# A change to a kernel

A Trainium2 kernel in raw Bass. Each change is traced through the code before it is run; then its result is given, and at the end why.

## The inputs

The reference program's inputs, by name, type and shape:

~~~text
x: float32 [16, 56, 128]
ctx_1024: float32 [16, 1500, 128]
fside_SxS2_0: float32 [56, 1500]
L0_attn_Wq: float32 [128, 128]
L0_attn_Wk: float32 [128, 128]
L0_attn_Wv: float32 [128, 128]
L0_attn_Wo: float32 [128, 128]
L0_xattn_W_q: float32 [128, 1024]
L0_xattn_W_k: float32 [128, 1024]
L0_xattn_W_v: float32 [128, 1024]
L0_xattn_W_out: float32 [1024, 128]
L0_xattn_b_out: float32 [128]
L0_ffn_gate_w: float32 [128, 8]
L0_ffn_w1: float32 [8, 128, 512]
L0_ffn_w2: float32 [8, 512, 128]
L1_attn_wq_c: float32 [128]
L1_attn_wq_b: float32 [128]
L1_attn_wk_c: float32 [128]
L1_attn_wk_b: float32 [128]
L1_attn_wv_c: float32 [128]
L1_attn_wv_b: float32 [128]
L1_attn_wo_c: float32 [128]
L1_attn_wo_b: float32 [128]
L1_xattn_W_q: float32 [128, 128]
L1_xattn_b_q: float32 [128]
L1_xattn_W_k: float32 [128, 128]
L1_xattn_b_k: float32 [128]
L1_xattn_W_v: float32 [128, 128]
L1_xattn_b_v: float32 [128]
L1_xattn_W_o: float32 [128, 128]
L1_xattn_b_o: float32 [128]
L1_ffn_Wg: float32 [128, 8]
L1_ffn_bg: float32 [8]
L1_ffn_Wt: float32 [128, 1]
L1_ffn_bt: float32 [1]
L1_ffn_W1: float32 [8, 128, 512]
L1_ffn_b1: float32 [8, 512]
L1_ffn_W2: float32 [8, 512, 128]
L1_ffn_b2: float32 [8, 128]
~~~

## The kernel

This version passes the check below. Parts that the changes do not touch are left out, as marked.

~~~python
import math
import numpy as np
import concourse.bass as bass
from concourse import mybir
from contextlib import ExitStack
B, S, D = 16, 56, 128
NTOK = B * S
HALF = NTOK // 2
HB = B // 2
NH = 16
HQ = NH * S
NT = HQ // 128
HD = D // NH
XD = 64
S2 = 1500
KC = 125
NC = S2 // KC
KB = 500
NKB = S2 // KB
E = 8
FF = 512
NF = FF // 128
CAP = 2 * S // E
EPS = 1e-5
THRESHOLD = 0.125
TROWS = (128, 2 * S)
GROUPS = ((4, 3), (4, 4))
GA = 4
QUAD = 4 * HD
WCOLS = E + 1
HL_COLS = 4 * S2 + 4 * HQ + 2 * NC * 128 + 6 * 512 + S2 + HQ
CONST_LOADS = 6
SA_LOADS, XA_LOADS, FFN_LOADS = 12, 9, 6 + B
def decoder_kernel(nc, t, out):
    fp32, fp32r = mybir.dt.float32, mybir.dt.float32r
    ALU, ACT, AX = mybir.AluOpType, mybir.ActivationFunctionType, mybir.AxisListType.X
    ctx = ExitStack()
    with ctx:
        def sb(name, shape, dt=fp32):
            return ctx.enter_context(nc.sbuf_tensor(name, shape, dt))
        def sem(name):
            return ctx.enter_context(nc.semaphore(name))
        ident = sb("ident", [128, 128])
        ones = sb("ones", [128, 128])
# ... lines 45 to 48 left out
        expert_mask = sb("expert_mask", [128, E])
# ... lines 50 to 61 left out
        b1 = sb("b1", [128, 2, E * NF])
        b2 = sb("b2", [128, D])
        X = sb("X", [128, NTOK])
        QO = sb("QO", [128, B, HQ])
# ... lines 66 to 76 left out
        HL = sb("HL", [128, HL_COLS], fp32r)
        hl_taken = [0]
        def halved(rows, cols):
            at = hl_taken[0]
            hl_taken[0] += cols
            assert hl_taken[0] <= HL_COLS, hl_taken
            return HL[0:rows, at:at + cols]
# ... lines 84 to 86 left out
        bias_rows = halved(128, S2)
        bias_sel = halved(128, HQ)
        w1 = [ctxT[:, i * FF:(i + 1) * FF] for i in range(2)]
        w2 = [ctxV[:, i * NF:(i + 1) * NF, :] for i in range(2)]
        k_now = vo_fold[:, :, :].rearrange("p h c -> p (h c)")[:, 4 * 128:4 * 128 + S2]
        hl_taken = [0]
        kH_flat, kL_flat = halved(128, S2), halved(128, S2)
        k_quad = [[halved(3 * QUAD, S2) for j in range(4)] for i in range(2)]
        q_quad_diag = [halved(3 * QUAD, HQ) for i in range(2)]
        def tile_prob(l, g, j):
            if l == 1 and g == 1 and j == 3:
                return ctxV[:, :, :].rearrange("p c d -> p (c d)")[0:TROWS[l], 0:S2]
            return prob[g][0:TROWS[l], j, :]
        hidden = prob[0][:, :, 0:NTOK]
        QO_flat = QO[:, :, :].rearrange("p b q -> p (b q)")
        taken = [0]
        def carve(rows, cols):
            at = taken[0]
            taken[0] += cols
            assert taken[0] <= B * HQ
            return QO_flat[0:rows, at:at + cols]
# ... lines 108 to 119 left out
        v_flat = carve(S, B * D)
        v_all = v_flat.rearrange("p (b d) -> p b d", b=B)
        v_now = [carve(S, D) for i in range(2)]
        sm_d = [carve(128, NT * S).rearrange("p (j s) -> p j s", j=NT) for i in range(2)]
        sm_p = [carve(128, NT * S + 128 - S) for i in range(2)]
        sm_pT = [carve(S, HQ) for i in range(2)]
        sm_stat = carve(128, 2 * 4 * NT).rearrange("p (i k j) -> p i k j", i=2, k=4)
        taken = [0]
        w_blk = carve(128, NTOK).rearrange("p (b s) -> p b s", b=B)
        w_blk_e = carve(128, 2 * NTOK).rearrange("p (a s) -> p a s", a=2)
        w_cols = carve(128, 2 * NTOK).rearrange("p (a s) -> p a s", a=2)
        gate = carve(S, B * WCOLS).rearrange("p (b e) -> p b e", b=B)
        gate2 = carve(S, B * E).rearrange("p (b e) -> p b e", b=B)
        routed = carve(S, B * E).rearrange("p (b e) -> p b e", b=B)
        gate_stat = carve(S, 4 * B).rearrange("p (k b) -> p k b", k=4)
        gT = carve(128, S)
        work, work2 = carve(128, 64), carve(128, 64)
        top8 = carve(128, 16).rearrange("p (r t) -> p r t", r=2)
        w_be = carve(128, S)
        prob0, prob1 = (prob[g][:, :, :].rearrange("p j n -> p (j n)") for g in range(2))
        XC, SQ, XN = (prob1[:, i * NTOK:(i + 1) * NTOK] for i in range(3))
# ... lines 141 to 143 left out
        PS = ctx.enter_context(nc.psum_tensor("PS", [128, 8, 512], fp32))
        PSF = PS[:, :, :].rearrange("p a b -> p (a b)")
        def two(bank):
            return PS[:, bank:bank + 2, 0:HALF]
        def halves(x):
            return x.rearrange("p (a b) -> p a b", a=2)
        ld_x, ld_const, ld_sa, ld_fold, ld_xa, ld_ffn, ld_bias = (
# ... lines 151 to 153 left out
        x_ready = sem("x_ready")
        ln_mean, ln_centred, ln_squared, ln_var, ln_std, xn_ready = (
            sem(n) for n in ("ln_mean", "ln_centred", "ln_squared", "ln_var", "ln_std", "xn_ready"))
        dve_step = sem("dve_step")
        pool_step = sem("pool_step")
        pool_count = [0]
        names = ("q k v qkv diag wo scores sub exp norm tr vnow trc pv att out").split()
        sa = [{n: sem(f"sa{l}_{n}") for n in names} for l in range(2)]
        fold_mm, fold_ev = sem("fold_mm"), sem("fold_ev")
        bias_split = sem("bias_split")
        names = ("q diag scores mx exp tr trc pv idiag inv invc norm out "
                 "qh trh tra stack kspl vspl kmm kev vmm vev vo wo qp qpa qpd").split()
        xa = [{n: sem(f"xa{l}_{n}") for n in names} for l in range(2)]
        ld_k = [sem(f"ld_k{l}") for l in range(2)]
        ld_v = sem("ld_v")
        names = ("logit gexp gsub gates gtr blk wsel wmm wcols h hact y ymul b2mm").split()
        ff = [{n: sem(f"ff{l}_{n}") for n in names} for l in range(2)]
        ld_w = [[sem(f"ld_w{l}{i}") for i in range(2)] for l in range(2)]
        class Chain:
            def __init__(self):
                self.count = 0
            def link(self, eng, ins):
                ins.then_inc(dve_step, 1)
                self.count = self.count + 1
                eng.wait_ge(dve_step, self.count)
        def norm_tensor(pe, n):
# ... lines 180 to 183 left out
            else:
                pe.wait_ge(x_ready, n)
            for h in range(2):
                mm = nc.tensor.matmul(PS[:, h, 0:HALF], mean_w[:, :], X[:, h * HALF:(h + 1) * HALF],
# ... lines 188 to 194 left out
        def norm_scalar(act, n):
            act.wait_ge(ln_centred, n + 1)
            nc.scalar.activation(SQ[:, :], XC[:, :], ACT.Square).then_inc(ln_squared, 1)
            act.wait_ge(ln_var, n + 1)
            nc.scalar.activation(halves(SQ[:, :]), two(2), ACT.Sqrt, bias=eps[:, 0:1]).then_inc(ln_std, 1)
        def norm_vector(dve, n, chain):
            dve.wait_ge(ln_mean, n + 1)
            nc.vector.tensor_tensor(halves(XC[:, :]), halves(X[:, :]), two(0), ALU.subtract)\
                .then_inc(ln_centred, 1)
            dve.wait_ge(ln_std, n + 1)
            chain.link(dve, nc.vector.reciprocal(SQ[:, :], SQ[:, :]))
            nc.vector.tensor_tensor(XN[:, :], XC[:, :], SQ[:, :], ALU.mult).then_inc(xn_ready, 1)
        def wait_past(eng, signal, b, back):
            if not isinstance(b, int) or b >= back:
                eng.wait_ge(signal, b - (back - 1))
        def live(b):
            return not isinstance(b, int) or 0 <= b < B
        def rounds(eng, step):
            for i in range(4):
                step(i, i % 2)
            with eng.Fori(4, B - 3, 2) as i:
                step(i, 0)
                step(i + 1, 1)
            for i in range(B - 2, B + 2):
                step(i, i % 2)
        def self_tensor(pe, l, n):
            m = sa[l]
            if l == 0:
                pe.wait_ge(ld_sa, 16 * SA_LOADS)
            pe.wait_ge(xn_ready, n + 1)
            for w in range(2):
                for h in range(2):
# ... lines 227 to 234 left out
            def scores(b, p):
                wait_past(pe, m["sub"], b, 2)
                pe.wait_ge(m["diag"], b + 1)
                for j in range(NT):
                    mm = nc.tensor.matmul(PS[:, p, j * S:(j + 1) * S], q_diag[p][:, j * 128:(j + 1) * 128],
                                          k_all[:, bass.ds(b * S, S)], start=True, stop=True)
                mm.then_inc(m["scores"], 1)
            def turn(b, p):
                pe.wait_ge(m["norm"], b + 1)
                base = (2 + 2 * p) * 512
                for j in range(NT):
                    mm = nc.tensor.transpose(PSF[:, base + j * 128:base + (j + 1) * 128],
                                             sm_p[p][:, j * S:j * S + 128], ident[:, :])
                mm.then_inc(m["tr"], 1)
            def await_values(b):
                pe.wait_ge(m["vnow"], b + 1)
                pe.wait_ge(m["trc"], b + 1)
                wait_past(pe, m["att"], b, 2)
            def values(b, p):
                for j in range(4):
                    r = slice(32 * j, 32 * j + 32)
                    mm = nc.tensor.matmul(PS[r, 6 + p, 0:4 * S], v_now[p][:, r],
                                          sm_pT[p][:, j * 4 * S:(j + 1) * 4 * S], start=True, stop=True)
                mm.then_inc(m["pv"], 1)
            scores(0, 0)
            scores(1, 1)
            def step(i, p):
                if live(i + 2):
                    scores(i + 2, p)
                if live(i - 2):
                    await_values(i - 2)
                if live(i - 1):
                    turn(i - 1, 1 - p)
                if live(i - 2):
                    values(i - 2, p)
# ... lines 270 to 276 left out
            mm.then_inc(m["out"], 1)
        def self_gpsimd(pool, l):
            m = sa[l]
            def diagonal(b, p):
                wait_past(pool, m["scores"], b, 2)
                q = q_all[:, bass.ds(b * S, S)].rearrange("p (a q) -> p a q", a=1)
                nc.gpsimd.tensor_tensor(
                    q_diag[p][:, :].rearrange("p (h q) -> p h q", h=NH), q.broadcast_to([128, NH, S]),
                    head_mask[:, :].rearrange("p (h a) -> p h a", a=1).broadcast_to([128, NH, S]),
                    ALU.mult).then_inc(m["diag"], 1)
            pool.wait_ge(m["qkv"], 1)
            diagonal(0, 0)
            diagonal(1, 1)
            pool.wait_ge(ld_sa, 16 * SA_LOADS)
            pool.wait_ge(m["qkv"], 3)
            nc.gpsimd.tensor_tensor(
                wo_quad,
                sa_w[l][:, 3, :].rearrange("p (a o) -> p a o", a=1).broadcast_to([128, 4, 128]),
                quad_mask[:, :].rearrange("p (h a) -> p h a", a=1).broadcast_to([128, 4, 128]),
                ALU.mult).then_inc(m["wo"], 1)
            with pool.Fori(2, B - 1, 2) as i:
                for k in range(2):
                    diagonal(i + k, k)
        def self_scalar(act, l):
            m = sa[l]
            def exps(b, p):
                act.wait_ge(m["sub"], b + 1)
                wait_past(act, m["norm"], b, 2)
                nc.scalar.activation(sm_d[p][:, :, :], sm_d[p][:, :, :], ACT.Exp).then_inc(m["exp"], 1)
            def copy_probs(b, p):
                act.wait_ge(m["tr"], b + 1)
                wait_past(act, m["pv"], b, 2)
                base = (2 + 2 * p) * 512
                nc.scalar.activation(sm_pT[p][:, 0:HQ], PSF[0:S, base:base + HQ], ACT.Copy).then_inc(m["trc"], 1)
            def take_values(b, p):
                wait_past(act, m["pv"], b, 2)
                nc.scalar.activation(v_now[p][:, :], v_flat[:, bass.ds(b * D, D)], ACT.Copy).then_inc(m["vnow"], 1)
            def copy_out(b, p):
                act.wait_ge(m["pv"], b + 1)
                nc.scalar.activation(att[:, bass.ds(b * 4 * S, 4 * S)], PS[:, 6 + p, 0:4 * S], ACT.Copy)\
                    .then_inc(m["att"], 1)
            act.wait_ge(m["qkv"], 3)
            exps(0, 0)
            def step(i, p):
                if live(i + 1):
                    exps(i + 1, 1 - p)
                if live(i - 2):
                    copy_out(i - 2, p)
                if live(i - 1):
                    take_values(i - 1, 1 - p)
                    copy_probs(i - 1, 1 - p)
# ... lines 328 to 359 left out
            def stat(p, k):
                return sm_stat[:, p, k, :]
            def spread(x):
                return x.rearrange("p (j a) -> p j a", a=1).broadcast_to([128, NT, S])
            def centre(b, p):
                dve.wait_ge(m["scores"], b + 1)
                sc = PS[:, p, 0:NT * S].rearrange("p (j k) -> p j k", j=NT)
                chain.link(dve, nc.vector.tensor_reduce(stat(p, 0), sc, AX, ALU.max))
                wait_past(dve, m["norm"], b, 2)
                nc.vector.tensor_tensor(sm_d[p][:, :, :], sc, spread(stat(p, 0)), ALU.subtract)\
                    .then_inc(m["sub"], 1)
            def normalise(b, p):
                dve.wait_ge(m["exp"], b + 1)
                chain.link(dve, nc.vector.tensor_reduce(stat(p, 1), sm_d[p][:, :, :], AX, ALU.add))
                chain.link(dve, nc.vector.reciprocal(stat(p, 2), stat(p, 1)))
                wait_past(dve, m["tr"], b, 2)
                nc.vector.tensor_tensor(sm_p[p][:, 0:NT * S].rearrange("p (j s) -> p j s", j=NT), sm_d[p][:, :, :], spread(stat(p, 2)), ALU.mult)\
                    .then_inc(m["norm"], 1)
            centre(0, 0)
            start = chain.count
            def step(i, p):
                if live(i):
                    chain.count = i * 3 + start
                if live(i + 1):
                    centre(i + 1, 1 - p)
                if live(i):
                    normalise(i, p)
# ... lines 387 to 393 left out
        def fold_tensor(pe):
            pe.wait_ge(ld_fold, 16 * 4)
            for k in range(8):
                odd, r = k // 2 % 2, slice(XD * (k // 2 % 2), XD * (k // 2 % 2) + XD)
                for j in range(4):
                    pair = 4 * (k % 2) + j
                    mm = nc.tensor.matmul(PS[:, k, j * 128:(j + 1) * 128], fold_in[r, 2 * (k // 4), pair, :],
                                          fold_in[r, 2 * (k // 4) + 1, pair, :], start=True, stop=True)
                mm.then_inc(fold_mm, 1)
        def fold_scalar(act):
            for k in range(8):
                act.wait_ge(fold_mm, k + 1)
                dst = (qk_fold, vo_fold)[k // 4][:, :, :].rearrange("p (g a) c -> p a g c", a=2)
                nc.scalar.activation(dst[:, k // 2 % 2, 4 * (k % 2):4 * (k % 2) + 4, :],
                                     PS[:, k, :].rearrange("p (h c) -> p h c", h=4), ACT.Copy,
                                     scale=XD ** -0.5 if k < 4 else 1.0).then_inc(fold_ev, 1)
        def bias_vector(dve, chain):
            f, s = prob0[:, 0:S2], prob0[:, S2:S2 + HQ]
            dve.wait_ge(ld_bias, 48)
            nc.vector.tensor_copy(bias_sel, s)
            chain.link(dve, nc.vector.tensor_copy(bias_rows, f))
            nc.vector.tensor_tensor(bias_rows[64:128, :], f[64:128, :], bias_rows[64:128, :].bitcast(fp32),
                                    ALU.subtract).then_inc(bias_split, 1)
        def by_scalar(g, k):
            return k % 3 == 0 or g == 0 and k % 3 == 2
        def slot_chunks(l, s):
            if s < GA:
                return 1, range(3 * s, 3 * s + 3)
            n = NC // GROUPS[l][1]
            return 0, range(n * (s - GA), n * (s - GA) + n)
        def copied(m, b, g, k):
            mine = [(h, c) for h in range(2) for c in range(NC) if by_scalar(h, c) == by_scalar(g, k)]
            return m["tra" if by_scalar(g, k) else "trc"], len(mine) * b + mine.index((g, k)) + 1
# ... lines 427 to 555 left out
            def products(b, par, g, k, first):
                if k >= 2:
                    product(b, par, g, k - 2)
                elif not first:
                    pb, pp, pg = (b, par, 0) if g else (b - 1, 1 - par, 1)
                    product(pb, pp, pg, NC - 2 + k)
                    if k == 1:
                        sums(pb, pg)
# ... lines 564 to 639 left out
            def once(x):
                o = ones[0:x.shape[0], 0:1]
                if len(x.shape) == 3:
                    o = o.rearrange("p (a b) -> p a b", a=1)
                return o.broadcast_to(list(x.shape))
            def link(ins):
                ins.then_inc(pool_step, 1)
                pool_count[0] = pool_count[0] + 1
                steps[0] += 1
                pool.wait_ge(pool_step, pool_count[0])
            def halve(hi, lo, x, last):
                link(nc.gpsimd.tensor_tensor(hi, x, once(x), ALU.mult))
                nc.gpsimd.tensor_tensor(lo, x, hi.bitcast(fp32), ALU.subtract).then_inc(last, 1)
# ... lines 653 to 690 left out
            def context(b):
                pool.wait_ge(ld_v, (b + 1) * 16)
                for i in range(3):
                    wait_past(pool, m["pv"], 2 * NC * b + 4 * i, 9)
                    c = slice(4 * i, 4 * i + 4)
                    halve(vH[0:KC, c, :], vL[0:KC, c, :], ctxV[0:KC, c, :], m["vspl"])
            def batch(b, par):
                if not (isinstance(b, int) and b == B - 1):
                    queries(b + 1, 1 - par)
                    keys(b + 1, 1 - par)
                if l == 0:
                    context(b)
# ... lines 703 to 719 left out
            def load(b):
                if l == 0:
                    wait_past(sp, m["kspl"], b, 1)
                else:
                    wait_past(sp, m["vmm"], 3 * b, 1)
                sp.dma_start(ctxT[:, :], t["ctx_T"][bass.ds(b, 1), :, :].rearrange("a p n -> (a p) n"))\
                    .then_inc(ld_k[l], 16)
                if l == 0:
                    wait_past(sp, m["vspl"], 3 * b, 1)
                    sp.dma_start(ctxV[0:KC, :, :],
                                 t["ctx_1024"][bass.ds(b, 1), :, :].rearrange("a (c p) d -> (a p) c d", p=KC))\
                        .then_inc(ld_v, 16)
# ... lines 732 to 747 left out
            def keys(b, piece):
                act.wait_ge(m["kmm"], NKB * b + piece + 1)
                if piece == 0:
                    wait_past(act, m["kspl"], NKB * b, 1)
                nc.scalar.activation(k_now[:, piece * KB:(piece + 1) * KB], PS[:, 7, 0:KB], ACT.Identity,
                                     bias=xa_bias[:, 1:2]).then_inc(m["kev"], 1)
# ... lines 754 to 780 left out
            def copy_inv(b, g):
                n = 128 * GROUPS[l][g] if l == 0 else TROWS[l]
                act.wait_ge(m["inv"], 2 * b + g + 1)
                wait_past(act, m["norm"], 2 * b + g, 1)
                nc.scalar.activation(inv_cols[:, 0:n], PS[:, 7, 0:n], ACT.Copy).then_inc(m["invc"], 1)
            def chunk(b, g, k, first):
                if l == 1 and k == 0 and not first:
                    copy_inv(*((b, 0) if g else (b - 1, 1)))
                copy_chunk(b, g, k)
                if l == 0 and k == 1 and not first:
                    copy_inv(*((b, 0) if g else (b - 1, 1)))
# ... lines 792 to 827 left out
        def cross_vector(dve, l, chain):
# ... lines 829 to 838 left out
            else:
                nc.vector.tensor_copy(wq_quad, xa_w[:, 0, :].rearrange("p (j a c) -> p j a c", j=4, a=1)
                                      .broadcast_to([128, 4, 3, QUAD])).then_inc(m["vo"], 1)
                for j in range(4):
                    dve.wait_ge(m["qp"], j + 1)
# ... lines 844 to 846 left out
            def values(b, par, piece):
                dve.wait_ge(m["vmm"], 3 * b + piece + 1)
                if piece == 0:
                    wait_past(dve, m["pv"], 2 * NC * b, 2 * NC + 1)
                nc.vector.tensor_tensor(
                    vals[par][0:KC, 4 * piece:4 * piece + 4, :],
                    PS[0:KC, 7, :].rearrange("p (c d) -> p c d", c=4),
                    xa_bv[0:KC, :].rearrange("p (a d) -> p a d", a=1).broadcast_to([KC, 4, D]),
                    ALU.add).then_inc(m["vev"], 1)
            def maxima(b, s):
                r = slice(0, TROWS[l])
                for j in range(NKB):
                    dve.wait_ge(m["scores"], NKB * (tiles * b + s) + j + 1)
                    ins = nc.vector.tensor_reduce(part_max[r, s % 2, j:j + 1], PS[r, j, 0:KB], AX, ALU.max)
                    if j < NKB - 1:
                        ins.then_inc(dve_step, 1)
                        chain.count = chain.count + 1
                chain.link(dve, ins)
                wait_past(dve, m["exp"], NKB * (tiles * b + s) + NKB - 1, NKB * tiles)
                nc.vector.tensor_reduce(neg_max[r, s:s + 1], part_max[r, s % 2, :], AX, ALU.max, negate=True)\
                    .then_inc(m["mx"], 1)
            def copy_chunk(b, g, k):
                at = 2 * NC * b + NC * g + k
                n = TROWS[l] * GROUPS[l][g]
                if l == 0:
                    dve.wait_ge(m["trh"], at + 1)
                    wait_past(dve, m["pv"], at, 3)
                    nc.vector.tensor_tensor(pL[k % 3][0:KC, 0:n], PS[0:KC, 3 + k % 2, 0:n],
                                            pH[k % 3][0:KC, 0:n].bitcast(fp32), ALU.subtract)\
                        .then_inc(m["trc"], 1)
                elif not by_scalar(g, k):
                    dve.wait_ge(m["tr"], at + 1)
                    wait_past(dve, m["pv"], at, 3)
                    nc.vector.tensor_copy(pT[k % 3][0:KC, 0:n], PS[0:KC, 3 + k % 2, 0:n]).then_inc(m["trc"], 1)
            def reciprocals(b, g):
# ... lines 882 to 887 left out
                nc.vector.tensor_tensor(
# ... lines 889 to 891 left out
                    row_inv[r, c].rearrange("p (j a) -> p j a", a=1).broadcast_to([n, size, n]),
                    ALU.mult).then_inc(m["idiag"], 1)
            def scale_out(b, g):
                dve.wait_ge(m["invc"], 2 * b + g + 1)
                dve.wait_ge(m["pv"], 2 * NC * b + NC * g + NC)
                n = 128 * GROUPS[l][g] if l == 0 else TROWS[l]
                dst = QO_flat[:, bass.ds(b * HQ + g * GA * 128, n)] if l == 0 else \
                    out_q[:, bass.ds(b * 4 * S + g * n, n)]
                nc.vector.tensor_tensor(dst, PS[:, 5 + g, 0:n], inv_cols[:, 0:n], ALU.mult).then_inc(m["norm"], 1)
            def chunk(b, g, k, first):
                copy_chunk(b, g, k)
                if k == 2 and not first:
                    scale_out(*((b, 0) if g else (b - 1, 1)))
                if k == NC - 1:
                    reciprocals(b, g)
            def queries(b, par, part):
                dve.wait_ge(m["qh"], b + 1)
                n = HQ // 2
                c = slice(part * n, part * n + n)
                nc.vector.tensor_tensor(qL[par][:, c], QO_flat[:, bass.ds(b * HQ + part * n, n)],
                                        qH[par][:, c].bitcast(fp32), ALU.subtract).then_inc(m["q"], 1)
            def batch(b, par):
                first = isinstance(b, int) and b == 0
# ... lines 915 to 949 left out
            nc.vector.scalar_tensor_tensor(halves(X[:, :]), two(0), bias, halves(X[:, :]), ALU.add, ALU.add)\
                .then_inc(x_ready, 1)
        def experts_tensor(pe, l, n):
            m = ff[l]
            ng = E if l == 0 else WCOLS
            pe.wait_ge(xn_ready, n + 1)
            if l == 0:
                pe.wait_ge(ld_ffn, 16 * FFN_LOADS)
            for b in range(B):
                mm = nc.tensor.matmul(PS[0:S, 6, b * ng:(b + 1) * ng], XN[:, b * S:(b + 1) * S],
                                      gate_w[l][:, 0:ng], start=True, stop=True)
            mm.then_inc(m["logit"], 1)
            pe.wait_ge(m["gates"], 1)
            nc.tensor.transpose(PS[:, 7, 0:S], routed[:, :, :].rearrange("p b e -> p (b e)"),
                                ident[0:S, 0:S]).then_inc(m["gtr"], 1)
            pe.wait_ge(m["blk"], 1)
            if l == 1:
                for a in range(2):
                    mm = nc.tensor.matmul(PS[:, 4 + a, 0:HALF], b2[:, :],
                                          w_blk[:, a * HB:(a + 1) * HB, :], start=True, stop=True)
                mm.then_inc(m["b2mm"], 1)
            def expert(e, par):
                pe.wait_ge(ld_w[l][par], (e // 2 + 1) * 32 if isinstance(e, int) else (e - par) * 16 + 32)
                for f in range(NF):
                    p = f % 2
                    wait_past(pe, m["hact"], NF * e + f, 2)
                    for a in range(2):
                        mm = nc.tensor.matmul(PS[:, 2 * p + a, 0:HALF], w1[par][:, f * 128:(f + 1) * 128],
                                              XN[:, a * HALF:(a + 1) * HALF], start=True, stop=True)
                    mm.then_inc(m["h"], 1)
                pe.wait_ge(m["wsel"], e + 1)
                wait_past(pe, m["wcols"], e, 1)
                for a in range(2):
                    mm = nc.tensor.matmul(PS[:, 6 + a, 0:HALF], ones[:, :],
                                          w_blk_e[:, par, a * HALF:(a + 1) * HALF], start=True, stop=True)
                mm.then_inc(m["wmm"], 1)
                if isinstance(e, int) and e == 0:
                    if l == 1:
                        pe.wait_ge(m["ymul"], 1)
                else:
                    pe.wait_ge(m["ymul"], e + l)
                for f in range(NF):
                    pe.wait_ge(m["hact"], NF * e + f + 1)
                    for a in range(2):
                        mm = nc.tensor.matmul(PS[:, 4 + a, 0:HALF], w2[par][:, f, :],
                                              hidden[:, f, a * HALF:(a + 1) * HALF],
                                              start=f == 0, stop=f == NF - 1)
                mm.then_inc(m["y"], 1)
            expert(0, 0)
            expert(1, 1)
            with pe.Fori(2, E - 1, 2) as i:
                expert(i, 0)
                expert(i + 1, 1)
        def experts_sync(sp, l):
            m = ff[l]
            def load(e, par):
                wait_past(sp, m["y"], e, 2)
                w1s = t["L0_ffn_w1" if l == 0 else "L1_ffn_W1"]
                w2s = t["L0_ffn_w2" if l == 0 else "L1_ffn_W2"]
                sp.dma_start(w1[par], w1s[bass.ds(e, 1), :, :].rearrange("a c f -> (a c) f"))\
                    .then_inc(ld_w[l][par], 16)
                sp.dma_start(w2[par], w2s[bass.ds(e, 1), :, :].rearrange("a (g p) d -> (a p) g d", p=128))\
                    .then_inc(ld_w[l][par], 16)
            if l == 0:
                sp.wait_ge(xa[0]["kspl"], B)
                sp.wait_ge(xa[0]["vspl"], 3 * B)
            else:
                sp.wait_ge(xa[1]["vmm"], 3 * B)
                sp.wait_ge(x_ready, 5)
            load(0, 0)
            load(1, 1)
            with sp.Fori(2, E - 1, 2) as i:
                load(i, 0)
                load(i + 1, 1)
        def experts_scalar(act, l):
            m = ff[l]
            func = ACT.Gelu if l == 0 else ACT.Gelu_apprx_tanh
            act.wait_ge(m["gsub"], 1)
            ins = nc.scalar.activation(gate[:, :, 0:E], gate[:, :, 0:E], ACT.Exp)
            if l == 1:
                ins = nc.scalar.activation(gate[:, :, E:WCOLS], gate[:, :, E:WCOLS], ACT.Exp, scale=-1.0)
            ins.then_inc(m["gexp"], 1)
            def expert(e, par):
                for f in range(NF):
                    act.wait_ge(m["h"], NF * e + f + 1)
                    if f == 0:
                        wait_past(act, m["y"], e, 1)
                    bias = b1[:, l, bass.ds(e * NF + f, 1)]
                    nc.scalar.activation(halves(hidden[:, f, :]), two(2 * (f % 2)), func, bias=bias)\
                        .then_inc(m["hact"], 1)
                act.wait_ge(m["wmm"], e + 1)
                wait_past(act, m["ymul"], e + l, 2 + l)
                nc.scalar.activation(halves(w_cols[:, par, :]), two(6), ACT.Copy).then_inc(m["wcols"], 1)
            expert(0, 0)
            expert(1, 1)
            with act.Fori(2, E - 1, 2) as i:
                expert(i, 0)
                expert(i + 1, 1)
        def experts_vector(dve, l, chain):
            m = ff[l]
            ng = E if l == 0 else WCOLS
            G = gate[:, :, 0:E]
            def per_batch(x):
                return x.rearrange("p (b a) -> p b a", a=1).broadcast_to([S, B, E])
            st = [gate_stat[:, k, :] for k in range(4)]
            dve.wait_ge(m["logit"], 1)
            logits = PS[0:S, 6, 0:B * ng].rearrange("p (b e) -> p b e", b=B)
            if l == 0:
                chain.link(dve, nc.vector.tensor_copy(G, logits))
            else:
                chain.link(dve, nc.vector.tensor_tensor(
                    gate[:, :, :], logits,
                    gate_b[:, :].rearrange("p (a e) -> p a e", a=1).broadcast_to([S, B, WCOLS]), ALU.add))
            chain.link(dve, nc.vector.tensor_reduce(st[0], G, AX, ALU.max))
            nc.vector.tensor_tensor(G, G, per_batch(st[0]), ALU.subtract).then_inc(m["gsub"], 1)
            dve.wait_ge(m["gexp"], 1)
            chain.link(dve, nc.vector.tensor_reduce(st[1], G, AX, ALU.add))
            chain.link(dve, nc.vector.reciprocal(st[2], st[1]))
            if l == 0:
                nc.vector.tensor_tensor(routed[:, :, :], G, per_batch(st[2]), ALU.mult).then_inc(m["gates"], 1)
            else:
                chain.link(dve, nc.vector.tensor_tensor(gate2[:, :, :], G, per_batch(st[2]), ALU.mult))
# ... lines 1072 to 1082 left out
                nc.vector.tensor_tensor(routed[:, :, :], gate2[:, :, :], per_batch(st[0]), ALU.mult)\
                    .then_inc(m["gates"], 1)
            dve.wait_ge(m["gtr"], 1)
            if l == 0:
                rest = CAP - 8
# ... lines 1088 to 1096 left out
                chain.link(dve, nc.vector.tensor_scalar(work[:, 0:S], work[:, 0:S], -1.0, None, ALU.is_equal))
                chain.link(dve, nc.vector.tensor_tensor(w_be[:, :], gT[:, :], work[:, 0:S], ALU.mult))
            else:
                chain.link(dve, nc.vector.tensor_copy(w_be[:, :], PS[:, 7, 0:S]))
            ins = nc.vector.tensor_tensor(
                w_blk[:, :, :], w_be[:, :].rearrange("p (a s) -> p a s", a=1).broadcast_to([128, B, S]),
                batch_mask[:, :].rearrange("p (b a) -> p b a", a=1).broadcast_to([128, B, S]), ALU.mult)
            ins.then_inc(m["blk"], 1)
            dve.wait_ge(m["blk"], 1)
            def select(e, par):
                wait_past(dve, m["wmm"], e, 2)
                nc.vector.tensor_scalar(w_blk_e[:, par, :], w_blk[:, :, :].rearrange("p b s -> p (b s)"),
                                        expert_mask[:, bass.ds(e, 1)], None, ALU.mult).then_inc(m["wsel"], 1)
            if l == 1:
                dve.wait_ge(m["b2mm"], 1)
                nc.vector.tensor_tensor(halves(X[:, :]), halves(X[:, :]), two(4), ALU.add).then_inc(m["ymul"], 1)
            select(0, 0)
            start = chain.count
            def expert(e, par, final=False):
                if not final:
                    select(e + 1, 1 - par)
                dve.wait_ge(m["y"], e + 1)
                dve.wait_ge(m["wcols"], e + 1)
                ins = nc.vector.tensor_tensor(halves(XC[:, :]), two(4), halves(w_cols[:, par, :]), ALU.mult)
                ins.then_inc(m["ymul"], 1)
                dve.wait_ge(m["ymul"], e + 1 + l)
                ins = nc.vector.tensor_tensor(X[:, :], X[:, :], XC[:, :], ALU.add)
                if final:
                    ins.then_inc(x_ready, 1)
                else:
                    chain.link(dve, ins)
            expert(0, 0)
            with dve.Fori(1, E - 2, 2) as i:
                chain.count = i + start
                expert(i, 1)
                expert(i + 1, 0)
            chain.count = start + E - 1
            expert(E - 1, 1, final=True)
        block = ctx.enter_context(nc.Block())
        @block.sync
        def _(sp):
            sp.dma_start(X[:, :], t["x_T"]).then_inc(ld_x, 16)
            for w, name in enumerate(("xa0_qT", "xa0_kT", "xa0_vT", "L0_xattn_W_out")):
                sp.dma_start(fold_in[:, w, :, :], t[name].rearrange("(g p) c -> p g c", p=128))\
                    .then_inc(ld_fold, 16)
            for w, name in enumerate(("sa0_q", "sa0_k", "sa0_v", "sa0_o")):
                sp.dma_start(sa_w[0][:, w, :], t[name]).then_inc(ld_sa, 16)
            for w, name in enumerate(("sa1_q", "sa1_k", "sa1_v", "sa1_o")):
                sp.dma_start(sa_w[1][:, w, :], t[name]).then_inc(ld_sa, 16)
            sp.wait_ge(consts_set, 2)
            sp.dma_start(prob0[0:S, 0:S2], t["fside_SxS2_0"]).then_inc(ld_bias, 16)
            sp.dma_start(prob0[64:64 + S, 0:S2], t["fside_SxS2_0"]).then_inc(ld_bias, 16)
            sp.dma_start(prob0[:, S2:S2 + HQ], t["bias_sel"]).then_inc(ld_bias, 16)
            cross_sync(sp, 0)
            experts_sync(sp, 0)
            cross_sync(sp, 1)
            experts_sync(sp, 1)
            sp.wait_ge(x_ready, 6)
            sp.dma_start(out, X[:, :]).then_inc(out_done, 16)
            sp.wait_ge(out_done, 16)
        @block.gpsimd
        def _(pool):
            pool.wait_ge(ld_const, 16 * CONST_LOADS)
            self_gpsimd(pool, 0)
            cross_gpsimd(pool, 0)
            self_gpsimd(pool, 1)
            cross_gpsimd(pool, 1)
        @block.scalar
        def _(act):
            act.dma_start(ident[:, :], t["ident"]).then_inc(ld_const, 16)
            act.dma_start(head_mask[:, :], t["head_mask"]).then_inc(ld_const, 16)
            act.dma_start(rope[:, :, :], t["rope"]).then_inc(ld_const, 16)
            act.dma_start(quad_mask[:, :], t["quad_mask"]).then_inc(ld_const, 16)
            act.dma_start(batch_mask[:, :], t["batch_mask"]).then_inc(ld_const, 16)
            act.dma_start(expert_mask[:, :], t["expert_mask"]).then_inc(ld_const, 16)
            act.dma_start(gate_w[0][:, 0:E], t["L0_ffn_gate_w"]).then_inc(ld_ffn, 16)
            act.dma_start(gate_w[1][:, 0:E], t["L1_ffn_Wg"]).then_inc(ld_ffn, 16)
            act.dma_start(gate_w[1][:, E:WCOLS], t["L1_ffn_Wt"]).then_inc(ld_ffn, 16)
            act.dma_start(gate_b[:, 0:E], t["L1_ffn_bg"].broadcast_to([S, E])).then_inc(ld_ffn, 16)
            act.dma_start(gate_b[:, E:WCOLS], t["L1_ffn_bt"].broadcast_to([S, 1])).then_inc(ld_ffn, 16)
            act.dma_start(b1[:, 1, :], t["b1_cols"]).then_inc(ld_ffn, 16)
            for b in range(B):
                act.dma_start(b2[b * E:(b + 1) * E, :], t["L1_ffn_b2"]).then_inc(ld_ffn, 16)
            for w, name in enumerate(("L1_attn_wq_b", "L1_attn_wk_b")):
                act.dma_start(sa_bias[:, w:w + 1], t[name]).then_inc(ld_sa, 16)
            act.dma_start(sa_bias[:, 3:4], t["L1_attn_wo_b"]).then_inc(ld_sa, 16)
            act.dma_start(sa_bv[:, :], t["sa_bv"].broadcast_to([128, D])).then_inc(ld_sa, 16)
            for w, name in enumerate(("xa1_q", "xa1_k", "xa1_v", "xa1_o")):
                act.dma_start(xa_w[:, w, :], t[name]).then_inc(ld_xa, 16)
            act.dma_start(xa_bq[:, :], t["xa_bq"]).then_inc(ld_xa, 16)
            for w, name in ((1, "L1_xattn_b_k"), (3, "L1_xattn_b_o"),
                            (4, "L0_xattn_b_out")):
                act.dma_start(xa_bias[:, w:w + 1], t[name]).then_inc(ld_xa, 16)
            act.dma_start(xa_bv[:, :], t["xa_bv"].broadcast_to([128, D])).then_inc(ld_xa, 16)
            act.wait_ge(consts_set, 1)
            fold_scalar(act)
            norm_scalar(act, 0)
            self_scalar(act, 0)
            norm_scalar(act, 1)
            cross_scalar(act, 0)
            norm_scalar(act, 2)
            act.wait_ge(ld_ffn, 16 * FFN_LOADS)
            experts_scalar(act, 0)
            norm_scalar(act, 3)
            self_scalar(act, 1)
            norm_scalar(act, 4)
            act.wait_ge(ld_xa, 16 * XA_LOADS)
            cross_scalar(act, 1)
            norm_scalar(act, 5)
            experts_scalar(act, 1)
        @block.tensor
        def _(pe):
            pe.wait_ge(ld_const, 16 * CONST_LOADS)
            fold_tensor(pe)
            norm_tensor(pe, 0)
            self_tensor(pe, 0, 0)
            norm_tensor(pe, 1)
            cross_tensor(pe, 0, 1)
            norm_tensor(pe, 2)
            experts_tensor(pe, 0, 2)
            norm_tensor(pe, 3)
            self_tensor(pe, 1, 3)
            norm_tensor(pe, 4)
            cross_tensor(pe, 1, 4)
            norm_tensor(pe, 5)
            experts_tensor(pe, 1, 5)
        @block.vector
        def _(dve):
            chain = Chain()
            nc.vector.memset(b1[:, 0, :], 0.0)
            nc.vector.memset(ones[:, :], 1.0)
            nc.vector.memset(mean_w[:, :], 1.0 / D)
            nc.vector.memset(eps[:, :], EPS).then_inc(consts_set, 1)
            nc.vector.memset(prob[0][:, 0, :], 0.0).then_inc(consts_set, 1)
            dve.wait_ge(ld_x, 16)
            norm_vector(dve, 0, chain)
            dve.wait_ge(ld_sa, 16 * SA_LOADS)
            self_vector(dve, 0, chain)
            bias_vector(dve, chain)
            norm_vector(dve, 1, chain)
            dve.wait_ge(ld_xa, 16 * XA_LOADS)
            cross_vector(dve, 0, chain)
            norm_vector(dve, 2, chain)
            dve.wait_ge(ld_ffn, 16 * FFN_LOADS)
            experts_vector(dve, 0, chain)
            norm_vector(dve, 3, chain)
            self_vector(dve, 1, chain)
            norm_vector(dve, 4, chain)
            cross_vector(dve, 1, chain)
            norm_vector(dve, 5, chain)
            experts_vector(dve, 1, chain)
def kernel(**inputs):
# ... lines 1249 to 1292 left out
    t = {k[3:]: nc.dram_tensor(k, a.shape, mybir.dt.from_np(a.dtype), kind="ExternalInput").ap()
         for k, a in arrays.items()}
    out = nc.dram_tensor("out_0", (D, NTOK), mybir.dt.float32, kind="ExternalOutput").ap()
# ... lines 1296 to 1300 left out
~~~

## The check

Each version is built for the chip and then run in the instruction-level simulator with its race detector on. The run must end, and the outputs must be finite and agree with the reference within bounds. A version can fail by a data race, a semaphore race, a deadlock, NaN or inf, wrong values, a read of memory that it has not written, or a refusal by the build. The simulator fills memory that was never written with NaN and refuses most reads of bytes that still belong to an earlier tile.

## Change 1, to the kernel above

~~~diff
--- before.py
+++ after.py
@@ -93,6 +93,13 @@
         kH_flat, kL_flat = halved(128, S2), halved(128, S2)
         k_quad = [[halved(3 * QUAD, S2) for j in range(4)] for i in range(2)]
         q_quad_diag = [halved(3 * QUAD, HQ) for i in range(2)]
+        hl_taken = [0]
+        xn_hl = [halved(128, NTOK) for i in range(2)]
+        w1_hl = [[halved(128, FF) for h in range(2)] for i in range(2)]
+        w2_hl = [[halved(128, FF) for h in range(2)] for i in range(2)]
+        hid_hl = [halved(128, NF * NTOK) for h in range(2)]
+        w_blk_hl = [halved(128, NTOK) for h in range(2)]
+        mask_cols = [halved(128, 128) for i in range(2)]
         def tile_prob(l, g, j):
             if l == 1 and g == 1 and j == 3:
                 return ctxV[:, :, :].rearrange("p c d -> p (c d)")[0:TROWS[l], 0:S2]
@@ -126,7 +133,6 @@
         sm_stat = carve(128, 2 * 4 * NT).rearrange("p (i k j) -> p i k j", i=2, k=4)
         taken = [0]
         w_blk = carve(128, NTOK).rearrange("p (b s) -> p b s", b=B)
-        w_blk_e = carve(128, 2 * NTOK).rearrange("p (a s) -> p a s", a=2)
         w_cols = carve(128, 2 * NTOK).rearrange("p (a s) -> p a s", a=2)
         gate = carve(S, B * WCOLS).rearrange("p (b e) -> p b e", b=B)
         gate2 = carve(S, B * E).rearrange("p (b e) -> p b e", b=B)
@@ -166,7 +172,7 @@
         xa = [{n: sem(f"xa{l}_{n}") for n in names} for l in range(2)]
         ld_k = [sem(f"ld_k{l}") for l in range(2)]
         ld_v = sem("ld_v")
-        names = ("logit gexp gsub gates gtr blk wsel wmm wcols h hact y ymul b2mm").split()
+        names = ("logit gexp gsub gates gtr blk xsp bsp w1sp w2sp wsel wmm wcols h hact hhi hlo y ymul b2mm").split()
         ff = [{n: sem(f"ff{l}_{n}") for n in names} for l in range(2)]
         ld_w = [[sem(f"ld_w{l}{i}") for i in range(2)] for l in range(2)]
         class Chain:
@@ -968,42 +974,86 @@
                     mm = nc.tensor.matmul(PS[:, 4 + a, 0:HALF], b2[:, :],
                                           w_blk[:, a * HB:(a + 1) * HB, :], start=True, stop=True)
                 mm.then_inc(m["b2mm"], 1)
-            def expert(e, par):
-                pe.wait_ge(ld_w[l][par], (e // 2 + 1) * 32 if isinstance(e, int) else (e - par) * 16 + 32)
-                for f in range(NF):
-                    p = f % 2
-                    wait_past(pe, m["hact"], NF * e + f, 2)
-                    for a in range(2):
-                        mm = nc.tensor.matmul(PS[:, 2 * p + a, 0:HALF], w1[par][:, f * 128:(f + 1) * 128],
-                                              XN[:, a * HALF:(a + 1) * HALF], start=True, stop=True)
-                    mm.then_inc(m["h"], 1)
+            def three_passes(dst, a_hl, b_hl, first, last):
+                nc.tensor.matmul(dst, a_hl[0], b_hl[0], start=first, stop=False)
+                nc.tensor.matmul(dst, a_hl[0], b_hl[1], start=False, stop=False)
+                return nc.tensor.matmul(dst, a_hl[1], b_hl[0], start=False, stop=last)
+            def hidden_product(e, par, f):
+                if f == 0:
+                    pe.wait_ge(m["w1sp"], e + 1)
+                wait_past(pe, m["hact"], NF * e + f, 2)
+                for a in range(2):
+                    mm = three_passes(PS[:, 2 * (f % 2) + a, 0:HALF],
+                                      [w[:, f * 128:(f + 1) * 128] for w in w1_hl[par]],
+                                      [x[:, a * HALF:(a + 1) * HALF] for x in xn_hl], True, True)
+                mm.then_inc(m["h"], 1)
+            def gates_product(e, par):
                 pe.wait_ge(m["wsel"], e + 1)
                 wait_past(pe, m["wcols"], e, 1)
                 for a in range(2):
-                    mm = nc.tensor.matmul(PS[:, 6 + a, 0:HALF], ones[:, :],
-                                          w_blk_e[:, par, a * HALF:(a + 1) * HALF], start=True, stop=True)
+                    for h in range(2):
+                        mm = nc.tensor.matmul(PS[:, 6 + a, 0:HALF], mask_cols[par],
+                                              w_blk_hl[h][:, a * HALF:(a + 1) * HALF], start=h == 0, stop=h == 1)
                 mm.then_inc(m["wmm"], 1)
-                if isinstance(e, int) and e == 0:
-                    if l == 1:
-                        pe.wait_ge(m["ymul"], 1)
-                else:
-                    pe.wait_ge(m["ymul"], e + l)
+            def output_product(e, par, f):
+                if f == 0:
+                    pe.wait_ge(m["w2sp"], e + 1)
+                    if isinstance(e, int) and e == 0:
+                        if l == 1:
+                            pe.wait_ge(m["ymul"], 1)
+                    else:
+                        pe.wait_ge(m["ymul"], e + l)
+                pe.wait_ge(m["hlo"], NF * e + f + 1)
+                for a in range(2):
+                    at = f * NTOK + a * HALF
+                    mm = three_passes(PS[:, 4 + a, 0:HALF],
+                                      [w[:, f * 128:(f + 1) * 128] for w in w2_hl[par]],
+                                      [x[:, at:at + HALF] for x in hid_hl], f == 0, f == NF - 1)
+                mm.then_inc(m["y"], 1)
+            def step(e, par, final=False):
+                gates_product(e, par)
                 for f in range(NF):
-                    pe.wait_ge(m["hact"], NF * e + f + 1)
-                    for a in range(2):
-                        mm = nc.tensor.matmul(PS[:, 4 + a, 0:HALF], w2[par][:, f, :],
-                                              hidden[:, f, a * HALF:(a + 1) * HALF],
-                                              start=f == 0, stop=f == NF - 1)
-                mm.then_inc(m["y"], 1)
-            expert(0, 0)
-            expert(1, 1)
-            with pe.Fori(2, E - 1, 2) as i:
-                expert(i, 0)
-                expert(i + 1, 1)
+                    if not final:
+                        hidden_product(e + 1, 1 - par, f)
+                    output_product(e, par, f)
+            pe.wait_ge(m["xsp"], 1)
+            for f in range(NF):
+                hidden_product(0, 0, f)
+            pe.wait_ge(m["bsp"], 1)
+            step(0, 0)
+            step(1, 1)
+            with pe.Fori(2, E - 3, 2) as i:
+                step(i, 0)
+                step(i + 1, 1)
+            step(E - 2, 0)
+            step(E - 1, 1, final=True)
+        def experts_gpsimd(pool, l):
+            m = ff[l]
+            pool.wait_ge(x_ready, 2 if l == 0 else 5)
+            def halve(hl, x, signal):
+                nc.gpsimd.tensor_tensor(hl[0], x, ones[:, 0:1].broadcast_to([128, FF]), ALU.mult)\
+                    .then_inc(pool_step, 1)
+                pool_count[0] = pool_count[0] + 1
+                pool.wait_ge(pool_step, pool_count[0])
+                nc.gpsimd.tensor_tensor(hl[1], x, hl[0].bitcast(fp32), ALU.subtract).then_inc(signal, 1)
+            def weights(e, par):
+                pool.wait_ge(ld_w[l][par], (e // 2 + 1) * 32 if isinstance(e, int) else (e - par) * 16 + 32)
+                wait_past(pool, m["h"], NF * e, NF + 1)
+                halve(w1_hl[par], w1[par], m["w1sp"])
+                wait_past(pool, m["y"], NF * e, NF + 1)
+                halve(w2_hl[par], w2[par].rearrange("p g d -> p (g d)"), m["w2sp"])
+            weights(0, 0)
+            weights(1, 1)
+            start = pool_count[0]
+            with pool.Fori(2, E - 1, 2) as i:
+                pool_count[0] = (i - 2) * 2 + start
+                weights(i, 0)
+                weights(i + 1, 1)
+            pool_count[0] = start + 2 * (E - 2)
         def experts_sync(sp, l):
             m = ff[l]
             def load(e, par):
-                wait_past(sp, m["y"], e, 2)
+                wait_past(sp, m["w2sp"], e, 2)
                 w1s = t["L0_ffn_w1" if l == 0 else "L1_ffn_W1"]
                 w2s = t["L0_ffn_w2" if l == 0 else "L1_ffn_W2"]
                 sp.dma_start(w1[par], w1s[bass.ds(e, 1), :, :].rearrange("a c f -> (a c) f"))\
@@ -1029,28 +1079,49 @@
             if l == 1:
                 ins = nc.scalar.activation(gate[:, :, E:WCOLS], gate[:, :, E:WCOLS], ACT.Exp, scale=-1.0)
             ins.then_inc(m["gexp"], 1)
-            def expert(e, par):
-                for f in range(NF):
-                    act.wait_ge(m["h"], NF * e + f + 1)
-                    if f == 0:
-                        wait_past(act, m["y"], e, 1)
-                    bias = b1[:, l, bass.ds(e * NF + f, 1)]
-                    nc.scalar.activation(halves(hidden[:, f, :]), two(2 * (f % 2)), func, bias=bias)\
-                        .then_inc(m["hact"], 1)
+            def gelu(e, f):
+                act.wait_ge(m["h"], NF * e + f + 1)
+                wait_past(act, m["hlo"], NF * e + f, NF)
+                bias = b1[:, l, bass.ds(e * NF + f, 1)]
+                nc.scalar.activation(halves(hidden[:, f, :]), two(2 * (f % 2)), func, bias=bias)\
+                    .then_inc(m["hact"], 1)
+            def high(e, f):
+                act.wait_ge(m["hact"], NF * e + f + 1)
+                wait_past(act, m["y"], NF * e + f, NF)
+                nc.scalar.activation(hid_hl[0][:, f * NTOK:(f + 1) * NTOK], hidden[:, f, :], ACT.Copy)\
+                    .then_inc(m["hhi"], 1)
+            def copy_gates(e, par):
                 act.wait_ge(m["wmm"], e + 1)
                 wait_past(act, m["ymul"], e + l, 2 + l)
                 nc.scalar.activation(halves(w_cols[:, par, :]), two(6), ACT.Copy).then_inc(m["wcols"], 1)
-            expert(0, 0)
-            expert(1, 1)
-            with act.Fori(2, E - 1, 2) as i:
-                expert(i, 0)
-                expert(i + 1, 1)
+            def step(e, par, final=False):
+                if not final:
+                    gelu(e + 1, 0)
+                high(e, NF - 1)
+                copy_gates(e, par)
+                if not final:
+                    for f in range(1, NF):
+                        gelu(e + 1, f)
+                        high(e + 1, f - 1)
+            gelu(0, 0)
+            for f in range(1, NF):
+                gelu(0, f)
+                high(0, f - 1)
+            step(0, 0)
+            step(1, 1)
+            with act.Fori(2, E - 3, 2) as i:
+                step(i, 0)
+                step(i + 1, 1)
+            step(E - 2, 0)
+            step(E - 1, 1, final=True)
         def experts_vector(dve, l, chain):
             m = ff[l]
             ng = E if l == 0 else WCOLS
             G = gate[:, :, 0:E]
             def per_batch(x):
                 return x.rearrange("p (b a) -> p b a", a=1).broadcast_to([S, B, E])
+            chain.link(dve, nc.vector.tensor_copy(xn_hl[0], XN[:, :]))
+            nc.vector.tensor_tensor(xn_hl[1], XN[:, :], xn_hl[0].bitcast(fp32), ALU.subtract).then_inc(m["xsp"], 1)
             st = [gate_stat[:, k, :] for k in range(4)]
             dve.wait_ge(m["logit"], 1)
             logits = PS[0:S, 6, 0:B * ng].rearrange("p (b e) -> p b e", b=B)
@@ -1103,19 +1174,31 @@
                 batch_mask[:, :].rearrange("p (b a) -> p b a", a=1).broadcast_to([128, B, S]), ALU.mult)
             ins.then_inc(m["blk"], 1)
             dve.wait_ge(m["blk"], 1)
+            flat = w_blk[:, :, :].rearrange("p b s -> p (b s)")
+            chain.link(dve, nc.vector.tensor_copy(w_blk_hl[0], flat))
+            nc.vector.tensor_tensor(w_blk_hl[1], flat, w_blk_hl[0].bitcast(fp32), ALU.subtract)\
+                .then_inc(m["bsp"], 1)
             def select(e, par):
                 wait_past(dve, m["wmm"], e, 2)
-                nc.vector.tensor_scalar(w_blk_e[:, par, :], w_blk[:, :, :].rearrange("p b s -> p (b s)"),
-                                        expert_mask[:, bass.ds(e, 1)], None, ALU.mult).then_inc(m["wsel"], 1)
+                nc.vector.tensor_copy(mask_cols[par], expert_mask[:, bass.ds(e, 1)].broadcast_to([128, 128]))\
+                    .then_inc(m["wsel"], 1)
+            def low(e, f):
+                dve.wait_ge(m["hhi"], NF * e + f + 1)
+                at = slice(f * NTOK, (f + 1) * NTOK)
+                nc.vector.tensor_tensor(hid_hl[1][:, at], hidden[:, f, :], hid_hl[0][:, at].bitcast(fp32),
+                                        ALU.subtract).then_inc(m["hlo"], 1)
             if l == 1:
                 dve.wait_ge(m["b2mm"], 1)
                 nc.vector.tensor_tensor(halves(X[:, :]), halves(X[:, :]), two(4), ALU.add).then_inc(m["ymul"], 1)
             select(0, 0)
             start = chain.count
-            def expert(e, par, final=False):
+            def step(e, par, final=False):
+                low(e, NF - 1)
                 if not final:
                     select(e + 1, 1 - par)
-                dve.wait_ge(m["y"], e + 1)
+                    for f in range(NF - 1):
+                        low(e + 1, f)
+                dve.wait_ge(m["y"], NF * e + NF)
                 dve.wait_ge(m["wcols"], e + 1)
                 ins = nc.vector.tensor_tensor(halves(XC[:, :]), two(4), halves(w_cols[:, par, :]), ALU.mult)
                 ins.then_inc(m["ymul"], 1)
@@ -1125,13 +1208,15 @@
                     ins.then_inc(x_ready, 1)
                 else:
                     chain.link(dve, ins)
-            expert(0, 0)
+            for f in range(NF - 1):
+                low(0, f)
+            step(0, 0)
             with dve.Fori(1, E - 2, 2) as i:
                 chain.count = i + start
-                expert(i, 1)
-                expert(i + 1, 0)
+                step(i, 1)
+                step(i + 1, 0)
             chain.count = start + E - 1
-            expert(E - 1, 1, final=True)
+            step(E - 1, 1, final=True)
         block = ctx.enter_context(nc.Block())
         @block.sync
         def _(sp):
@@ -1159,8 +1244,10 @@
             pool.wait_ge(ld_const, 16 * CONST_LOADS)
             self_gpsimd(pool, 0)
             cross_gpsimd(pool, 0)
+            experts_gpsimd(pool, 0)
             self_gpsimd(pool, 1)
             cross_gpsimd(pool, 1)
+            experts_gpsimd(pool, 1)
         @block.scalar
         def _(act):
             act.dma_start(ident[:, :], t["ident"]).then_inc(ld_const, 16)
~~~

### Trace

1. The hunks in order.
   - HL region: `hl_taken` restarts and carves `xn_hl`, `w1_hl`, `w2_hl`, `hid_hl`, `w_blk_hl`, `mask_cols` (all fp32r).
   - QO region: `w_blk_e` is dropped, so later carves move down 1792 columns.
   - Semaphores: `xsp bsp w1sp w2sp hhi hlo` are added.
   - PE experts: three-pass products in banks 0-5, mask product in banks 6-7, `y` now counts NF per expert.
   - Pool: new `experts_gpsimd` halves `w1` and `w2`. Sync: `load` waits on `w2sp` instead of `y`.
   - ACT: `gelu`, `high`, `copy_gates`, pipelined by one expert.
   - DVE: splits `XN` into `xn_hl` before the `logit` wait, splits `w_blk`, makes `mask_cols`, and adds `low`.
   - Loops and the Pool block gain the new calls.

2. HL space. HL_COLS = 6000 + 3584 + 3072 + 3072 + 1500 + 896 = 18124. The new carve is 1792 + 2048 + 2048 + 7168 + 1792 + 256 = 15104, inside the assert. `bias_rows` starts at column 15728, which is not overlapped. The QO carve only shrinks.

3. Reuse of HL after cross-attention 0. Pool starts with `pool.wait_ge(x_ready, 2 if l == 0 else 5)`. The increments of `x_ready` number self 0, cross 0, experts 0, self 1, cross 1, experts 1, so 2 and 5 each follow a cross block's output. DVE enters experts after `norm_vector(dve, 2, chain)`, itself behind `ln_mean`, which PE issues after `x_ready` n. The region is free on both paths.

4. Pool counts. `halve` adds one to `pool_step`, and `weights` calls it twice. Experts 0 and 1 give 4, then `start` is taken. At i=2 the count is `start`, at i=4 it is start+4, at i=6 start+8, matching two experts per trip. The exit value is start+12 for six experts. The low half waits for the high half through `pool.wait_ge(pool_step, pool_count[0])`, which also covers the rule of the Trainium skill's GPSIMD page that consecutive Pool instructions are no barrier.

5. Is `w1_hl[par]` overwritten while PE reads it? `wait_past(pool, m["h"], NF * e, NF + 1)`: e=0 and e=1 (4 < 5) do not wait; e=2 waits for h >= 4, expert 0 finished; e=7 waits for 24, expert 5 finished. The same arithmetic on `y` protects `w2_hl`. The DMA reload at e=2 waits for `w2sp` >= 1, the last Pool read of expert 0's weights. These close.

6. Does the PE/ACT/DVE ring lock? After the prologue, h can reach 4 with hact following.
   PE step 0 runs `gates_product` (wsel 1), then hidden (1,0) with hact >= 3, then output (0,0) with hlo >= 1. ACT has issued high(0,0) to high(0,2) by then, and DVE has low(0,0) to low(0,2).
   Output (0,3) needs hlo 4: low(0,3) needs hhi 4, which is high(0,3), behind gelu(1,0) needing h 5, which PE issued before output (0,0).
   Hidden (1,3) needs hact 6, which is gelu(1,1), behind `copy_gates(0)` needing wmm 1, already issued. High(1,0) needs y >= 1.
   DVE does low(1,0..2) before `dve.wait_ge(m["y"], NF * e + NF)`; these need y 1 to 3 and hhi 7, all ahead. Middle trip e=4: the same distances with offsets of 16. Last step: `final` skips the next expert's work on all three engines. No cycle.

7. Loop coverage. `Fori(2, E - 3, 2)` gives 2 and 4, covering steps 2 to 5, then 6 and 7 by hand. DVE has step 0, 1 to 6 in the loop, and 7. All eight are met, and parities agree.

8. `hidden` and `hid_hl` reuse. Gelu at e=1, f=0 waits for hlo >= 4-3 = 1, so low(0,0) has read the chunk. High(1,0) waits for y >= 1, so output (0,0) has read `hid_hl[0]`. Low(1,0) follows hhi 5, which itself follows y 1, so `hid_hl[1]` is free too.

9. Accumulation. Banks 4 and 5 are opened by `start` only on the first pass of f=0 and closed on the last pass of f=3. Each of the two banks holds one group. f=0 waits for `ymul` of the previous expert. Banks 6 and 7 wait for `wcols`. No two engines meet there.

10. The new DVE head of `experts_vector`: `chain.link(dve, nc.vector.tensor_copy(xn_hl[0], XN[:, :]))`. Who wrote XN, and what does DVE wait on between? The writer is the last line of `norm_vector`: `nc.vector.tensor_tensor(XN[:, :], XC[:, :], SQ[:, :], ALU.mult).then_inc(xn_ready, 1)`. It is not linked through the chain.
    The block body then runs `dve.wait_ge(ld_ffn, 16 * FFN_LOADS)` for n=2, and for n=5 calls `experts_vector(dve, 1, chain)` at once. `ld_ffn` counts DMAs, not XN. No DVE wait on `xn_ready` is printed between them; the lines from the function's head to this copy are all shown.
    Could an earlier `dve_step` wait cover it? The reciprocal's link precedes the XN write, and XN's completion increments only `xn_ready`. The link on the copy itself waits after the read.

11. Does DVE queue order make that read safe? The Trainium skill's VectorE page states that the per-op drain does not make a same-engine read-after-write safe: a `tensor_copy` of the tail of a tile just written read about 32 columns stale, and a semaphore removes it. The file keeps to this elsewhere: `ins.then_inc(m["blk"], 1)` is followed by `dve.wait_ge(m["blk"], 1)` before `w_blk` is read by the same engine, and `ymul` is waited on before `XC` is read.
    Before the change, the first DVE access after XN stood behind `dve.wait_ge(m["logit"], 1)`, whose producer had waited for `xn_ready`. The new copy stands ahead of that wait. The question stays open as a fault: 896 columns of XN written and read back to back with no order.

12. Other new DVE reads. `w_blk` is split after the `blk` wait, its low half after the chain link; `mask_cols` is guarded by `wmm`. `low` reads `hidden` and `hid_hl[0]` behind `hhi`, which follows `hact` on ACT. The second XN read follows the chain link on the copy, too late for the first.

13. Left-out lines: `cross_sync` has unprinted lines where layer 1 first reloads `ctxT`; whether they count `y` cannot be seen, and the verdict does not use them.

14. Weighing: layout, counts, ring and PSUM groups close. The unguarded XN read is present on every schedule at experts 0, the first new instruction that DVE meets. The race detector should report a write of XN and a read of XN on the vector engine that no semaphore orders. Forecast: a data race.

Verdict before the run: it fails with a data race (chance of passing: 6 in 100).

### Result

The version failed with a data race.

~~~text
RaceCondition: Single-core race (core 0)
READ(prob_b) without proper synchronization with prior op WRITE(prob_b) which is DVE instruction #1114, but this READ is only synchronized with DVE instructions through #1113.
Prior Instruction I-10828 : DVE TensorTensor wait:S[dve_step]>=454 out=[dt.float32@prob_b_set+1792:[[4500, 128], [1, 896]]] in=[dt.float32@prob_b_set:[[4500, 128], [1, 896]], dt.float32@prob_b_set+896:[[4500, 128], [1, 896]]] op=AluOpType.mult  update:S[xn_ready]++1
Current Instruction I-10830 : DVE TensorCopy wait:S[ld_ffn]>=352 out=[dt.float32r@HL_set:[[18124, 128], [1, 896]]] in=[dt.float32@prob_b_set+1792:[[4500, 128], [1, 896]]]  update:S[dve_step]++1
~~~

## Trying a fix

Steps 10 and 11 found it: I-10828 is the XN multiply that increments xn_ready, and I-10830 is the copy to xn_hl[0], waiting only on ld_ffn >= 352. DVE #1114 is the multiply; order reaches only #1113. The copy needs xn_ready at 3 and 6. Separately, cross_sync's left-out start may still count y.

~~~diff
--- before.py
+++ after.py
@@ -1072,4 +1072,5 @@
                 load(i, 0)
                 load(i + 1, 1)
+            sp.wait_ge(m["w2sp"], E)
         def experts_scalar(act, l):
             m = ff[l]
@@ -1121,4 +1122,5 @@
             def per_batch(x):
                 return x.rearrange("p (b a) -> p b a", a=1).broadcast_to([S, B, E])
+            dve.wait_ge(xn_ready, 3 * l + 3)
             chain.link(dve, nc.vector.tensor_copy(xn_hl[0], XN[:, :]))
             nc.vector.tensor_tensor(xn_hl[1], XN[:, :], xn_hl[0].bitcast(fp32), ALU.subtract).then_inc(m["xsp"], 1)
~~~

Norms 2 and 5 make the third and sixth xn_ready increments, so 3 * l + 3 orders both XN reads in each layer. The added w2sp wait keeps the next ctxT load behind Pool's last weight reads, even if a left-out wait still expects one y per expert. Pool reaches 8 without any later sync load, so the w2sp wait adds no cycle. The main risk is another fault, hidden by the first, around left-out lines or the reused HL region. Chance of passing: 80 in 100.

The patched version passed the check.

The run confirms that `dve.wait_ge(xn_ready, 3 * l + 3)` cures the reported race; the patched version was not run on a chip. The added `sp.wait_ge(m["w2sp"], E)` rests on a guess at `cross_sync`'s left-out lines, and no run tested it alone. It holds later sync loads until the last `w2` split, unless a left-out wait already does so. After layer 1 it is redundant, since `sp.wait_ge(x_ready, 6)` follows.

## Why change 1 failed

The rule is that vector-engine queue order does not make a same-engine read-after-write safe; it comes from the message and the Trainium skill's VectorE page. Before the change, the `logit` wait protected this point: PE raised `logit` only after waiting for `xn_ready`.

Whether a chip would be harmed is open: the page's measured `tensor_copy` read only the writer's tail, while this copy reads all 896 columns and reaches the tail last.

The trace in hindsight. Steps 10 and 11 decided it and hold; the message bears them out.

Recounted: 18124 and 15104 columns, `bias_rows` at 15728 (three carve lines before it are unprinted, but it and `bias_sel` fill the end if the region is full), Pool exit start+12, waits of 4 and 24 on `h`, and the hidden (1,3) wait of 6. The patched version adds two waits, on `xn_ready` and on `w2sp`, and leaves the PE, ACT and DVE ring of step 6 and the reuse in steps 5 and 8 as they were; these ran clean in the simulator. Step 13 named its left-out lines and rested nothing on them. No run showed a second fault.

To carry over. When a change makes the vector engine read what it wrote itself, check that a wait or an explicit drain between the two covers the write, for example a wait on the write's own semaphore or on one raised only after that semaphore was waited on, as `logit` was; queue order and a wait on an unrelated load do not order the two.
